# A change to a kernel

A Trainium2 kernel in Tile. Each change is traced through the code before it is run; then its result is given, and at the end why.

## The inputs

From the reference program:

~~~python
kernel_name = 'mk_flamingo_gated_d2_seqx_r4_61b352'
~~~

The reference program's inputs, by name, type and shape:

~~~text
x: float32 [4, 512, 512]
ctx_1024: float32 [4, 512, 256]
g_xattn: float32 [2]
g_ffn: float32 [2]
L0_xattn_Wq: float32 [128, 256]
L0_xattn_bq: float32 [128]
L0_xattn_Wk: float32 [128, 256]
L0_xattn_bk: float32 [128]
L0_ffn_pweight: float32 [512, 512, 4]
L0_ffn_nweight: float32 [512, 512, 4]
L0_ffn_exps: float32 [4]
L0_ffn_bexps: float32 [4]
L0_ffn_mask_weight: float32 [4]
L0_ffn_scale: float32 [1]
L0_ffn_pbias: float32 [512, 4]
L0_ffn_nbias: float32 [512, 4]
L0_ffn_biasscale: float32 [1]
L1_xattn_Wq: float32 [512, 2048]
L1_xattn_Wk: float32 [256, 2048]
L1_xattn_Wv: float32 [256, 2048]
L1_xattn_Wo: float32 [2048, 512]
L1_xattn_gq: float32 [128]
L1_xattn_gk: float32 [128]
L1_ffn_topk_idx: int32 [2, 256, 4]
L1_ffn_topk_weight: float32 [2, 256, 4]
L1_ffn_gate_weight: float32 [16, 352, 512]
L1_ffn_up_weight: float32 [16, 352, 512]
L1_ffn_down_weight: float32 [16, 512, 352]
~~~

## The kernel

This version passes the check below.

~~~python
import heapq
from contextlib import ExitStack
import concourse.bass as bass
import concourse.tile as tile
from concourse import mybir
from concourse.masks import make_identity
from concourse._compat import with_exitstack
F32 = mybir.dt.float32
I32 = mybir.dt.int32
AF = mybir.ActivationFunctionType
ALU = mybir.AluOpType
AX = mybir.AxisListType
P = 128
NB = 4
S = 512
DM = 512
CD = 256
D = 128
H = 16
G = 2
NG = H // G
NE = 16
FF = 352
TOPK = 4
NBITS = 4
NC = S // P
KC = DM // P
CC = CD // P
FCH = [(0, 128), (128, 128), (256, 96)]
NSLOT = 2 * NE - 1
SPILL = 1
TB = 32
NT = P // TB
EPS = 1e-5
STEP = float(2**NBITS - 1)
MAGIC = 12582912.0
SMALL = {}
_at = 0
for _name, _n in (
    ("g_xattn", 2), ("g_ffn", 2), ("exps", NBITS), ("bexps", NBITS), ("mask", NBITS),
    ("scale", 1), ("biasscale", 1), ("bq", 1), ("bk", 1), ("gq", 1), ("gk", 1),
    ("pbias", KC * NBITS), ("nbias", KC * NBITS), ("topw", NC * TOPK),
):
    SMALL[_name] = (_at, _at + _n)
    _at += _n
NSMALL = _at
@with_exitstack
def tile_gated_decoder(
    ctx: ExitStack,
    tc: tile.TileContext,
    x_d: bass.AP,
    ctxT_d: bass.AP,
    small_d: bass.AP,
    topi_d: bass.AP,
    wq0_d: bass.AP,
    wk0_d: bass.AP,
    pw_d: bass.AP,
    nw_d: bass.AP,
    wq1_d: bass.AP,
    wk1_d: bass.AP,
    wv1_d: bass.AP,
    wo1_d: bass.AP,
    gate_d: bass.AP,
    up_d: bass.AP,
    down_d: bass.AP,
    out_d: bass.AP,
):
    nc = tc.nc
    const = ctx.enter_context(tc.tile_pool(name="const", bufs=1))
    work = ctx.enter_context(tc.tile_pool(name="work", bufs=2))
    tiny = ctx.enter_context(tc.tile_pool(name="tiny", bufs=8))
    psum = ctx.enter_context(tc.tile_pool(name="psum", bufs=2, space=bass.MemoryType.PSUM))
    dram = ctx.enter_context(tc.tile_pool(name="dram", bufs=1, space=bass.MemoryType.DRAM))
    layer0 = ExitStack()
    pool0 = layer0.enter_context(tc.tile_pool(name="layer0", bufs=2))
    def ps(tag, bufs):
        return psum.tile([P, 512], F32, tag=tag, bufs=bufs, name=tag)
    def ps_a():
        return ps("psA", 3)
    def ps_s():
        return ps("psS", 2)
    def ps_t():
        return ps("psT", 2)
    def ps_o():
        return ps("psO", 1)
    def big():
        return work.tile([P, 4, 512], F32, tag="big", bufs=2, name="big")
    def lnt():
        return work.tile([P, KC, S], F32, tag="lnT", bufs=2, name="lnT")
    def row(tag, bufs):
        return work.tile([P, 512], F32, tag=tag, bufs=bufs, name=tag)
    def col(n, tag, bufs=8):
        return tiny.tile([P, n], F32, tag=tag, bufs=bufs, name=tag)
    x_sb = const.tile([P, NB * NC, DM], F32, name="x_sb")
    ctxT_v = ctxT_d.rearrange("(c p) t -> p c t", p=P)
    x_v = x_d.rearrange("(t p) d -> p t d", p=P)
    out_v = out_d.rearrange("(t p) d -> p t d", p=P)
    ctxs = {}
    def load_ctx(b):
        t = work.tile([P, CC, S], F32, tag="ctx", name="ctx")
        for c in range(CC):
            nc.sync.dma_start(t[:, c, :], ctxT_v[:, c, b * S : (b + 1) * S])
        ctxs[b] = t
    xTs = {}
    def load_x(b):
        nc.sync.dma_start(x_sb[:, b * NC : (b + 1) * NC, :], x_v[:, b * NC : (b + 1) * NC, :])
    wk_v = wk1_d.rearrange("(c p) n -> p c n", p=P)
    wv_v = wv1_d.rearrange("(c p) n -> p c n", p=P)
    GD = G * D
    groups = [(b, g) for b in range(NB) for g in range(NG)]
    wkv_of = {}
    def cols(m):
        g = groups[m][1]
        return slice(g * GD, (g + 1) * GD)
    def load_wkv(m):
        t = work.tile([P, CC, 2, GD], F32, tag="wkv", name="wkv")
        nc.sync.dma_start(t[:, :, 0, :], wk_v[:, :, cols(m)])
        nc.sync.dma_start(t[:, :, 1, :], wv_v[:, :, cols(m)])
        wkv_of[m] = t
    wqk0 = work.tile([P, G, DM], F32, tag="wo", name="wqk0")
    wq0, wk0 = (wqk0[:, a, 0 : CC * D].rearrange("p (c d) -> p c d", c=CC) for a in (0, 1))
    nc.sync.dma_start(wq0, wq0_d.rearrange("(c p) d -> p c d", p=P))
    load_ctx(0)
    nc.sync.dma_start(wk0, wk0_d.rearrange("(c p) d -> p c d", p=P))
    small = const.tile([P, NSMALL], F32, name="small")
    nc.sync.dma_start(small, small_d)
    load_wkv(0)
    load_x(0)
    load_ctx(1)
    topi = const.tile([P, NC * TOPK], I32, name="topi")
    ident = const.tile([P, P], F32, name="ident")
    make_identity(nc, ident)
    ones = const.tile([P, P], F32, name="ones")
    nc.gpsimd.memset(ones, 1.0)
    mhalf = const.tile([P, 16], F32, name="mhalf")
    nc.gpsimd.memset(mhalf, -0.5)
    same = const.tile([P, P], F32, name="same")
    nc.vector.tensor_reduce(
        same.rearrange("p (a r) -> p r a", r=TB)[:, :, 0],
        ident.rearrange("p (a r) -> p r a", r=TB), AX.X, ALU.add,
    )
    for a in range(1, P // TB):
        nc.vector.tensor_copy(same[:, a * TB : (a + 1) * TB], same[:, 0:TB])
    mine = const.tile([P, G * S // TB], F32, name="mine")
    nc.vector.tensor_reduce(
        mine[:, 0 : P // TB], ident.rearrange("p (a r) -> p a r", r=TB), AX.X, ALU.add
    )
    for c in range(1, G * NC):
        nc.vector.tensor_copy(mine[:, c * (P // TB) : (c + 1) * (P // TB)], mine[:, 0 : P // TB])
    def sm(name):
        lo, hi = SMALL[name]
        return small[:, lo:hi]
    tg = const.tile([P, 4], F32, name="tg")
    nc.scalar.activation(tg, small[:, 0:4], AF.Tanh)
    gqk = const.tile([P, 1], F32, name="gqk")
    nc.vector.tensor_scalar(gqk, sm("gq"), sm("gk"), -float(D) ** -0.5, ALU.mult, ALU.mult)
    def rsqrt(out, v, n):
        nc.gpsimd.tensor_tensor(out, v, mhalf[:, :n], ALU.pow)
    clock, pending, serial = [0], [], iter(range(1 << 30))
    def later(n, f):
        heapq.heappush(pending, (clock[0] + n, next(serial), f))
    def tick(n=1):
        clock[0] += n
        while pending and pending[0][0] <= clock[0]:
            heapq.heappop(pending)[2]()
    def rows_stats(b):
        stats = {}
        def chunk(c):
            if c == 0:
                stats["mv"] = tiny.tile([P, NC, 2], F32, tag="mv", name="mv")
            st = col(6, "st")
            nc.vector.bn_stats(st, x_sb[:, b * NC + c, :])
            nc.vector.bn_aggr(stats["mv"][:, c, :], st)
            if c == NC - 1:
                ve = col(NC, "ve")
                nc.vector.tensor_scalar(ve, stats["mv"][:, :, 1], EPS, None, ALU.add)
                stats["rs"] = col(NC, "rs")
                rsqrt(stats["rs"], ve, NC)
        return [lambda c=c: chunk(c) for c in range(NC)], stats
    def normalised(b, c, mv, rs):
        xn = row("y", 2)
        nc.vector.tensor_scalar(
            xn, x_sb[:, b * NC + c, :], mv[:, c, 0:1], rs[:, c : c + 1], ALU.subtract, ALU.mult
        )
        return xn
    def turned_rows(b, kept, make):
        pieces, stats = rows_stats(b)
        def chunk(c):
            if c == 0:
                kept[b] = make()
            xn = normalised(b, c, stats["mv"], stats["rs"])
            pt = ps_t()
            def turn():
                for k in range(KC):
                    nc.tensor.transpose(
                        pt[:, k * P : (k + 1) * P], xn[:, k * P : (k + 1) * P], ident
                    )
            later(3, turn)
            later(4, lambda: nc.scalar.copy(
                kept[b][:, :, c * P : (c + 1) * P], pt.rearrange("p (k q) -> p k q", k=KC)
            ))
        return pieces + [lambda c=c: chunk(c) for c in range(NC)]
    def turn_probs(e, tP, c):
        nc.vector.transpose(tP[:, :, c, :], e.rearrange("p (j r) -> p j r", r=TB))
    def move_probs(tP):
        pT = work.tile([P, NT, NC, P], F32, tag="big", bufs=2, name="big")
        for g in range(NT):
            for t in range(NT):
                nc.sync.dma_start(
                    pT[t * TB : (t + 1) * TB, g].rearrange("r j q -> r (j q)"),
                    tP[g * TB : (g + 1) * TB, t * NC : (t + 1) * NC].rearrange("r j c q -> r (j c q)"),
                )
        return pT
    def add_to_x(t, src, gate):
        nc.vector.scalar_tensor_tensor(x_sb[:, t, :], src, gate, x_sb[:, t, :], ALU.mult, ALU.add)
    qk0, es0, at0, gate0 = {}, {}, {}, {}
    def l0_heads(b, a):
        pp = ps_a()
        for c in range(CC):
            nc.tensor.matmul(
                pp, (wq0, wk0)[a][:, c, :], ctxs[b][:, c, :], start=(c == 0), stop=(c == CC - 1)
            )
            tick()
        qk0[b, a] = t = row("qT", 3)
        later(0, lambda: nc.scalar.activation(t, pp, AF.Identity, bias=sm(("bq", "bk")[a])))
    def l0_score(b, c):
        sc = ps_s()
        nc.tensor.matmul(sc, qk0[b, 0][:, c * P : (c + 1) * P], qk0[b, 1], start=True, stop=True)
        tick()
        den = col(1, "den")
        def top():
            nmax = col(1, "nmax")
            nc.vector.tensor_reduce(nmax, sc, AX.X, ALU.max, negate=True)
            es0[b, c] = row("prob", 3)
            nc.scalar.activation(es0[b, c], sc, AF.Exp, bias=nmax, accum_out=den)
        def share():
            rden = col(1, "rden")
            nc.vector.reciprocal(rden, den)
            nc.vector.tensor_scalar(es0[b, c], es0[b, c], rden, None, ALU.mult)
        later(0, top)
        later(2, share)
    def l0_turn(b, c):
        if c == 0:
            at0[b] = big()
        e, pt = es0.pop((b, c)), ps_t()
        for k in range(KC):
            nc.tensor.transpose(pt[:, k * P : (k + 1) * P], e[:, k * P : (k + 1) * P], ident)
        dst = at0[b][:, :, c * P : (c + 1) * P]
        copy = nc.vector.tensor_copy if c % 2 else nc.scalar.copy
        later(0, lambda: copy(dst, pt.rearrange("p (k q) -> p k q", k=KC)))
        tick(0.5)
    def l0_stats(b):
        pieces, stats = rows_stats(b)
        def gates():
            gate0[b] = gr = col(NC, "gr", 3)
            nc.vector.tensor_scalar(gr, stats["rs"], tg[:, 0:1], None, ALU.mult)
            gm = col(NC, "gm", 3)
            nc.vector.scalar_tensor_tensor(gm, stats["mv"][:, :, 0], -1.0, gr, ALU.mult, ALU.mult)
            for c in range(NC):
                x_c = x_sb[:, b * NC + c, :]
                later(c, lambda x_c=x_c, c=c: nc.scalar.activation(
                    x_c, x_c, AF.Identity, bias=gm[:, c : c + 1]
                ))
        return pieces[:-1] + [lambda: (pieces[-1](), later(3, gates))]
    def l0_rows(b, c):
        if c == 0:
            xTs[b] = lnt()
        pt = ps_t()
        for k in range(KC):
            nc.tensor.transpose(
                pt[:, k * P : (k + 1) * P], x_sb[:, b * NC + c, k * P : (k + 1) * P], ident
            )
        later(0, lambda: nc.scalar.copy(
            xTs[b][:, :, c * P : (c + 1) * P], pt.rearrange("p (k q) -> p k q", k=KC)
        ))
        tick(0.5)
    def l0_apply(b, c, amid):
        pp = ps_a()
        for k in range(KC):
            if k == KC // 2:
                amid()
            nc.tensor.matmul(
                pp, xTs[b][:, k, c * P : (c + 1) * P], at0[b][:, k, :], start=(k == 0), stop=(k == KC - 1)
            )
            tick()
        later(1, lambda: add_to_x(b * NC + c, pp, gate0[b][:, c : c + 1]))
    em = const.tile([P, NBITS], F32, name="em")
    nc.scalar.activation(em, sm("mask"), AF.Tanh, scale=0.5)
    nc.vector.tensor_scalar(em, em, 1.0, 0.25, ALU.add, ALU.mult)
    nc.vector.tensor_tensor(em, em, sm("exps"), ALU.mult)
    nc.vector.tensor_scalar(em, em, sm("scale"), None, ALU.mult)
    w0 = work.tile([P, KC, DM], F32, tag="tP", bufs=2, name="w0")
    pw_v = pw_d.rearrange("(c p) n o -> c p n o", p=P)
    nw_v = nw_d.rearrange("(c p) n o -> c p n o", p=P)
    HB = NBITS // 2
    def load_bits(i):
        c, n = divmod(i, 2)
        pw = pool0.tile([P, HB, DM], F32, tag="pw", name="pw")
        nw = pool0.tile([P, HB, DM], F32, tag="nw", name="nw")
        nc.sync.dma_start(pw, pw_v[c, :, n * HB : (n + 1) * HB, :])
        nc.sync.dma_start(nw, nw_v[c, :, n * HB : (n + 1) * HB, :])
        return pw, nw
    def weigh_bits(i):
        c, n = divmod(i, 2)
        pw, nw = bits[i]
        def add(j):
            bit = n * HB + j
            e = em[:, bit : bit + 1]
            if bit == 0:
                nc.vector.tensor_scalar(w0[:, c, :], pw[:, j, :], e, None, ALU.mult)
            else:
                nc.vector.scalar_tensor_tensor(
                    w0[:, c, :], pw[:, j, :], e, w0[:, c, :], ALU.mult, ALU.add
                )
        def more():
            if i + 2 < 2 * KC:
                bits[i + 2] = load_bits(i + 2)
        later(0, lambda: nc.scalar.activation(pw, pw, AF.Tanh, scale=0.5))
        later(3, lambda: nc.scalar.activation(nw, nw, AF.Tanh, scale=0.5))
        later(4, lambda: nc.gpsimd.tensor_tensor(pw, pw, nw, ALU.subtract))
        later(10, lambda: add(0))
        later(12, lambda: add(1))
        later(13, more)
    bits = {0: load_bits(0)}
    def layer0_attention():
        load_wkv(1)
        load_x(1)
        bits[1] = load_bits(1)
        load_x(2)
        load_x(3)
        nc.sync.dma_start(topi, topi_d)
        stats = l0_stats(0)
        l0_heads(0, 0)
        l0_heads(0, 1)
        for c in range(NC):
            keys_values(0, [c])
            l0_score(0, c)
            if c > 1:
                l0_rows(0, 2 * c - 4)
                l0_rows(0, 2 * c - 3)
            later(4, stats[c])
            if c > 1:
                l0_turn(0, c - 2)
        l0_heads(1, 0)
        l0_turn(0, 2)
        l0_heads(1, 1)
        load_ctx(3)
        l0_turn(0, 3)
        weigh_bits(0)
        route_on, bias_on = route(), bias_row()
        rows0 = [turned_rows(b, turned0, big) for b in range(NB)]
        for b in range(NB):
            stats = l0_stats(b + 1) if b + 1 < NB else None
            for c in range(NC):
                if c % 2 and 2 * b + (c + 1) // 2 < 2 * KC:
                    weigh_bits(2 * b + (c + 1) // 2)
                if b == 0 and c < 2:
                    keys_values(1, [2 * c, 2 * c + 1])
                if b == 0 and c == 1:
                    load_ctx(2)
                l0_apply(b, c, lambda: l0_score(b + 1, c) if b + 1 < NB else None)
                if b == 1:
                    later(3, lambda: next(bias_on, None))
                if b == NB - 2:
                    later(4, rows0[0][c])
                if b == NB - 1:
                    for f in (rows0[1][c], rows0[0][NC + c]):
                        later(2, f)
                    for j in range(2):
                        later(1 + j, lambda: next(route_on, None))
                    continue
                l0_rows(b + 1, c)
                later(2, stats[c])
                if c > 0:
                    l0_turn(b + 1, c - 1)
            if b + 2 < NB:
                l0_heads(b + 2, 0)
            if b + 1 < NB:
                l0_turn(b + 1, NC - 1)
            if b + 2 < NB:
                l0_heads(b + 2, 1)
                load_ctx(b)
        later(8, load_wq(0))
        load_wo(0)
        load_wo(1)
        first_rows = turned_rows(0, lx1, lnt)
        for b in range(NB - 1):
            for c in range(NC):
                linear(b, turned0[b], [c])
                for j in range(3):
                    later(1 + j, lambda: next(route_on, None))
                later(3, rows0[b + 1][NC + c])
                if b < NB - 2:
                    later(2, rows0[b + 2][c])
                if b == NB - 3:
                    later(4, first_rows[c])
                if b == NB - 2 and c < NC // 2:
                    for j in range(2):
                        later(2 * j, first_rows[NC + 2 * c + j])
        combine_rows(0)
        queries(0, 0)
        queries(0, 1)
        later(8, load_wq(1))
        linear(NB - 1, turned0[NB - 1], [0, 1])
    def bcast(ap, shape):
        return ap.to_broadcast(shape)
    tw = const.tile([P, NC * TOPK], F32, name="tw")
    nc.vector.tensor_scalar(tw, sm("topw"), tg[:, 3:4], 0.5, ALU.mult, ALU.mult)
    posi = const.tile([P, TOPK, NC], I32, name="posi")
    toki = const.tile([P, NC], I32, name="toki")
    rowi = const.tile([P, NSLOT], I32, name="rowi")
    wrow = const.tile([P, KC + len(FCH), NE], I32, name="wrow")
    over = const.tile([P, 1], I32, name="over")
    list_d = dram.tile([NSLOT * P, 1], I32, name="list_d")
    xn_d = dram.tile([S, DM], F32, name="xn_d")
    y_d = dram.tile([NSLOT * P, DM], F32, name="y_d")
    more_d = dram.tile([NSLOT * P, DM], F32, name="more_d")
    def route():
        def small_tile(shape, tag, dtype=F32):
            return pool0.tile(shape, dtype, tag=tag, bufs=1, name=tag)
        CE = [P, NC, NE]
        lower = small_tile([P, P], "lower")
        nc.gpsimd.affine_select(
            lower, ones, [[1, P]], ALU.is_gt, 0.0, base=0, channel_multiplier=-1
        )
        yield
        ei = small_tile([P, NE], "ei", I32)
        nc.gpsimd.iota(ei, [[1, NE]], base=0, channel_multiplier=0)
        ef = small_tile([P, NE], "ef")
        nc.vector.tensor_copy(ef, ei)
        yield
        nc.gpsimd.iota(toki, [[P, NC]], base=0, channel_multiplier=1)
        parti = small_tile([P, 1], "parti", I32)
        nc.gpsimd.iota(parti, [[0, 1]], base=0, channel_multiplier=1)
        partf = small_tile([P, 1], "partf")
        nc.vector.tensor_copy(partf, parti)
        yield
        zero = row("xgT", 1)
        nc.gpsimd.memset(zero, 0.0)
        blank = y_d[(NE + SPILL) * P :, :].rearrange("(s p) d -> p s d", p=P)
        nc.gpsimd.dma_start(blank, zero.unsqueeze(1).broadcast_to([P, NSLOT - NE - SPILL, DM]))
        none = small_tile([P, NSLOT], "none", I32)
        nc.gpsimd.memset(none, 0)
        nc.gpsimd.dma_start(list_d.rearrange("(p b) o -> p (b o)", p=P), none)
        yield
        idx = small_tile([P, NC * TOPK], "idx")
        nc.vector.tensor_copy(idx, topi)
        idx_v = idx.rearrange("p (c k) -> p c k", k=TOPK)
        ef_b = ef.unsqueeze(1).broadcast_to(CE)
        hit = work.tile([P, NT, G, NC, TB], F32, tag="tK", bufs=1, name="hit").rearrange(
            "p t g c r -> p (t g c r)"
        )[:, 0 : TOPK * NC * NE].rearrange("p (k c e) -> p k c e", k=TOPK, c=NC)
        for k in range(TOPK):
            nc.vector.tensor_tensor(
                hit[:, k], ef_b, idx_v[:, :, k].unsqueeze(2).broadcast_to(CE), ALU.is_equal
            )
        yield
        m = small_tile(CE, "m")
        nc.vector.tensor_tensor(m, hit[:, 0], hit[:, 1], ALU.max)
        nc.vector.tensor_tensor(m, m, hit[:, 2], ALU.max)
        nc.vector.tensor_tensor(m, m, hit[:, 3], ALU.max)
        mf = m.rearrange("p c e -> p (c e)")
        yield
        pr = ps_o()
        nc.tensor.matmul(pr[:, 0 : NC * NE], lower, mf, start=True, stop=True)
        nc.tensor.matmul(pr[:, NC * NE : 2 * NC * NE], ones, mf, start=True, stop=True)
        both = small_tile([P, 2, NC, NE], "both")
        nc.vector.tensor_copy(both.rearrange("p a c e -> p (a c e)"), pr[:, 0 : 2 * NC * NE])
        rank, n = both[:, 0], small_tile([P, NE], "n")
        nc.vector.tensor_copy(n, both[:, 1, 0])
        for c in range(1, NC):
            nc.vector.tensor_tensor(rank[:, c], rank[:, c], n, ALU.add)
            nc.vector.tensor_tensor(n, n, both[:, 1, c], ALU.add)
            yield
        yield
        extra = small_tile([P, NE], "extra")
        nc.vector.tensor_scalar(extra, n, P + 0.5, None, ALU.is_ge)
        for j in (2, 3):
            nc.vector.scalar_tensor_tensor(extra, n, j * P + 0.5, extra, ALU.is_ge, ALU.add)
        upto = extra
        for sh in (1, 2, 4, 8):
            nxt = small_tile([P, NE], f"upto{sh}")
            nc.vector.tensor_copy(nxt[:, 0:sh], upto[:, 0:sh])
            nc.vector.tensor_tensor(nxt[:, sh:], upto[:, sh:], upto[:, : NE - sh], ALU.add)
            yield
            upto = nxt
        nc.vector.tensor_copy(over, upto[:, NE - 1 : NE])
        yield
        blk = small_tile(CE, "blk")
        nc.vector.tensor_scalar(blk, rank, P - 0.5, None, ALU.is_ge)
        for j in (2, 3):
            nc.vector.scalar_tensor_tensor(blk, rank, j * P - 0.5, blk, ALU.is_ge, ALU.add)
        yield
        off = small_tile([P, NE], "off")
        nc.vector.tensor_tensor(off, upto, extra, ALU.subtract)
        nc.vector.tensor_tensor(off, off, ef, ALU.subtract)
        nc.vector.tensor_scalar(off, off, float(NE - 1), None, ALU.add)
        jump = small_tile(CE, "jump")
        nc.vector.tensor_tensor(jump, blk, off.unsqueeze(1).broadcast_to(CE), ALU.add)
        yield
        isover = small_tile(CE, "isover")
        nc.vector.tensor_scalar(isover, blk, 0.5, None, ALU.is_ge)
        nc.vector.tensor_tensor(jump, jump, isover, ALU.mult)
        nc.vector.tensor_tensor(jump, jump, blk, ALU.subtract)
        nc.vector.tensor_tensor(jump, jump, ef_b, ALU.add)
        yield
        pos = small_tile(CE, "pos")
        nc.vector.scalar_tensor_tensor(
            pos.rearrange("p c e -> p (c e)"), jump.rearrange("p c e -> p (c e)"), float(P),
            rank.rearrange("p c e -> p (c e)"), ALU.mult, ALU.add,
        )
        posf = small_tile([P, TOPK, NC], "posf")
        for k in range(TOPK):
            nc.vector.tensor_tensor(hit[:, k], hit[:, k], pos, ALU.mult)
            nc.vector.tensor_reduce(posf[:, k], hit[:, k], AX.X, ALU.add)
            yield
        nc.vector.tensor_copy(posi, posf)
        yield
        KE = [P, NE, NE]
        cmp = row("xgT", 1)[:, 0 : NE * NE].rearrange("p (k e) -> p k e", e=NE)
        nc.vector.tensor_tensor(
            cmp, upto.unsqueeze(1).broadcast_to(KE), ef.unsqueeze(2).broadcast_to(KE), ALU.is_le
        )
        yield
        oe = small_tile([P, NE], "oe")
        nc.vector.tensor_reduce(oe, cmp, AX.X, ALU.add)
        nc.vector.tensor_scalar(oe, oe, float(NE - 1), None, ALU.min)
        oer = small_tile([P, KC + len(FCH), NE], "oer")
        for k in range(KC + len(FCH)):
            size, at = (DM, k * P) if k < KC else (FF, (k - KC) * P)
            nc.vector.tensor_scalar(oer[:, k], oe, float(size), partf, ALU.mult, ALU.add)
            nc.vector.tensor_scalar(oer[:, k], oer[:, k], float(at), None, ALU.add)
            yield
        nc.vector.tensor_copy(wrow, oer)
    def list_rows():
        for k in range(TOPK):
            for c in range(NC):
                nc.gpsimd.indirect_dma_start(
                    out=list_d[:, :],
                    out_offset=bass.IndirectOffsetOnAxis(ap=posi[:, k, c : c + 1], axis=0),
                    in_=toki[:, c : c + 1],
                    in_offset=None,
                )
                yield
        nc.gpsimd.dma_start(rowi, list_d.rearrange("(b p) o -> p (b o)", p=P))
    brow, turned0 = [], {}
    def bias_row():
        db = const.tile([P, KC, NBITS], F32, name="db")
        dbf = db.rearrange("p c n -> p (c n)")
        nc.vector.tensor_tensor(dbf, sm("pbias"), sm("nbias"), ALU.subtract)
        bcol = const.tile([P, KC], F32, name="bcol")
        lo = SMALL["bexps"][0]
        nc.vector.tensor_scalar(bcol, db[:, :, 0], small[:, lo : lo + 1], None, ALU.mult)
        for n in range(1, NBITS):
            nc.vector.scalar_tensor_tensor(
                bcol, db[:, :, n], small[:, lo + n : lo + n + 1], bcol, ALU.mult, ALU.add
            )
        yield
        nc.vector.tensor_scalar(bcol, bcol, -1.0, 1.0, ALU.max, ALU.min)
        nc.vector.tensor_scalar(bcol, bcol, STEP, None, ALU.mult)
        nc.vector.tensor_scalar(bcol, bcol, MAGIC, None, ALU.add)
        nc.vector.tensor_scalar(bcol, bcol, MAGIC, None, ALU.subtract)
        nc.vector.tensor_scalar(bcol, bcol, 1.0 / STEP, sm("biasscale"), ALU.mult, ALU.mult)
        nc.vector.tensor_scalar(bcol, bcol, tg[:, 2:3], None, ALU.mult)
        yield
        pb = ps_o()
        for c in range(KC):
            bb = tiny.tile([P, P], F32, tag="bb", bufs=2, name="bb")
            nc.vector.tensor_scalar(bb, ones, bcol[:, c : c + 1], None, ALU.mult)
            nc.tensor.matmul(pb[:, c * P : (c + 1) * P], bb, ident, start=True, stop=True)
        yield
        brow.append(row("xg", 1))
        nc.vector.tensor_copy(brow[0], pb)
    def linear(b, lx, chunks):
        for c in chunks:
            t = b * NC + c
            nc.gpsimd.tensor_tensor(x_sb[:, t, :], x_sb[:, t, :], brow[0], ALU.add)
            pp = ps_a()
            for k in range(KC):
                nc.tensor.matmul(
                    pp, lx[:, k, c * P : (c + 1) * P], w0[:, k, :], start=(k == 0), stop=(k == KC - 1)
                )
                tick()
            later(1, lambda t=t, pp=pp: add_to_x(t, pp, tg[:, 2:3]))
    lx1 = {}
    wq_v = wq1_d.rearrange("(c p) n -> p c n", p=P)
    wo_v = wo1_d.rearrange("(h p) n -> p h n", p=P)
    wq_of, wo_of = {}, {}
    q_of, lxs_of, halves, rq_of, kn_of, k_of, v_of, o_of = {}, {}, {}, {}, {}, {}, {}, {}
    turned, moved, ends = {}, {}, {}
    n_heads = G * len(groups)
    HS, HK = S // 2, KC // 2
    def load_wq(m):
        w = work.tile([P, KC, GD], F32, tag="wq", bufs=1, name="wq")
        nc.sync.dma_start(w, wq_v[:, :, cols(m)])
        sums = work.tile([P, 3, HK, D], F32, tag="wqs", bufs=1, name="wqs")
        def quarter(h, a):
            return w[:, a * HK : (a + 1) * HK, h * D : (h + 1) * D]
        def combine():
            s1, s2, s4 = (sums[:, j] for j in range(3))
            s3 = quarter(1, 0)
            nc.gpsimd.tensor_tensor(s1, quarter(1, 0), quarter(1, 1), ALU.add)
            nc.gpsimd.tensor_tensor(s2, s1, quarter(0, 0), ALU.subtract)
            nc.gpsimd.tensor_tensor(s3, quarter(0, 0), s3, ALU.subtract)
            nc.gpsimd.tensor_tensor(s4, quarter(0, 1), s2, ALU.subtract)
            wq_of[m] = [quarter(0, 0), quarter(0, 1), s4, quarter(1, 1), s1, s2, s3]
        return combine
    def combine_rows(b):
        t = lx1[b]
        sums = work.tile([P, 3, HK, HS], F32, tag="lxs", bufs=1, name="lxs")
        def quarter(a, c):
            return t[:, a * HK : (a + 1) * HK, c * HS : (c + 1) * HS]
        t2, t3, t4 = (sums[:, j] for j in range(3))
        t1 = quarter(0, 1)
        nc.vector.tensor_tensor(t3, quarter(1, 1), quarter(0, 1), ALU.subtract)
        nc.vector.tensor_tensor(t1, quarter(0, 1), quarter(0, 0), ALU.subtract)
        nc.vector.tensor_tensor(t2, quarter(1, 1), t1, ALU.subtract)
        nc.vector.tensor_tensor(t4, quarter(1, 0), t2, ALU.subtract)
        lxs_of[b] = [quarter(0, 0), quarter(1, 0), quarter(1, 1), t4, t1, t2, t3]
    def load_wo(m):
        g = groups[m][1]
        t = work.tile([P, G, DM], F32, tag="wo", name="wo")
        nc.sync.dma_start(t, wo_v[:, g * G : (g + 1) * G, :])
        wo_of[m] = t
    def keys_values(m, chunks):
        b, wkv = groups[m][0], wkv_of[m]
        if m not in v_of:
            kn_of[m] = work.tile([P, NC, GD], F32, tag="kn", bufs=1, name="kn")
            v_of[m] = work.tile([P, NC, GD], F32, tag="v", bufs=3, name="v")
        kn, v = kn_of[m], v_of[m]
        def copies(c, pp):
            nc.scalar.copy(kn[:, c, :], pp[:, 0:GD])
            nc.scalar.copy(v[:, c, :], pp[:, GD : 2 * GD])
        for c in chunks:
            pp = ps_a()
            for k in range(CC):
                nc.tensor.matmul(
                    pp,
                    ctxs[b][:, k, c * P : (c + 1) * P],
                    wkv[:, k, :, :].rearrange("p a n -> p (a n)"),
                    start=(k == 0),
                    stop=(k == CC - 1),
                )
                tick()
            later(1, lambda c=c, pp=pp: copies(c, pp))
        if chunks[-1] < NC - 1:
            return
        st = {}
        def squares():
            st["kss"] = col(NC * G, "kss")
            sq = work.tile([P, NC, GD], F32, tag="sq", bufs=1, name="ksq")
            def chunk(c):
                for h in range(G):
                    at = slice(h * D, (h + 1) * D)
                    nc.scalar.activation(
                        sq[:, c, at], kn[:, c, at], AF.Square,
                        accum_out=st["kss"][:, c * G + h : c * G + h + 1],
                    )
            for c in range(NC):
                later(c, lambda c=c: chunk(c))
        def scale():
            kss = st["kss"]
            nc.vector.tensor_scalar(kss, kss, 1.0 / D, EPS, ALU.mult, ALU.add)
            rk = col(NC * G, "rk")
            rsqrt(rk, kss, NC * G)
            kn_v = kn.rearrange("p c (h d) -> p c h d", h=G)
            nc.gpsimd.tensor_tensor(
                kn_v, kn_v,
                rk.rearrange("p (c h) -> p c h", h=G).unsqueeze(3).broadcast_to([P, NC, G, D]),
                ALU.mult,
            )
        def turn():
            st["tK"] = work.tile([P, NT, G, NC, TB], F32, tag="tK", bufs=1, name="tK")
            for c in range(NC):
                nc.vector.transpose(
                    st["tK"][:, :, :, c, :].rearrange("p j h q -> p h j q"),
                    kn[:, c, :].rearrange("p (h j r) -> p h j r", h=G, r=TB),
                )
        def put_out():
            st["k_d"] = dram.tile([NT, TB, NT, G * P], F32, tag="k_d", bufs=2, name="k_d")
            nc.scalar.dma_start(
                st["k_d"].rearrange("t r j q -> (t r) (j q)"),
                st["tK"].rearrange("p j h c q -> p (j h c q)"),
            )
        def take_in():
            kT = work.tile([P, NT, G, P], F32, tag="kT", name="kT")
            for j in range(NT):
                nc.scalar.dma_start(
                    kT[j * TB : (j + 1) * TB].rearrange("r t h q -> r t (h q)"),
                    st["k_d"][:, :, j, :].rearrange("t r q -> r t q"),
                )
            k_of[m] = kT
        later(2, squares)
        later(6, scale)
        later(11, turn)
        later(14, put_out)
        later(18, take_in)
    def queries(m, part):
        ws, xs = wq_of[m], lxs_of[groups[m][0]]
        def product(j, out, start):
            for k in range(HK):
                nc.tensor.matmul(
                    out, ws[j][:, k, :], xs[j][:, k, :], start=start and k == 0, stop=k == HK - 1,
                    skip_group_check=True,
                )
                tick(0.5)
        if part == 0:
            px, py = ps_a(), ps_a()
            q_of[m] = q0, q1 = [row("qT", 3) for h in range(G)]
            u = row("u", 1)
            u2, u3 = u[:, 0:HS], u[:, HS:S]
            halves[m] = (px, py, u2, u3)
            def second():
                nc.scalar.copy(u2, px[:, 0:HS])
                nc.vector.tensor_tensor(u2, px[:, HS:S], u2, ALU.add)
            def fourth():
                nc.vector.tensor_tensor(u3, py[:, 0:HS], u2, ALU.add)
                nc.vector.tensor_tensor(q1[:, HS:S], py[:, HS:S], u3, ALU.add)
            product(0, px[:, 0:HS], True)
            product(5, px[:, HS:S], False)
            later(0, second)
            product(6, py[:, 0:HS], True)
            product(4, py[:, HS:S], False)
            later(0, fourth)
            return
        px, py, u2, u3 = halves.pop(m)
        q0, q1 = q_of[m]
        sq = work.tile([P, G, S], F32, tag="sq", bufs=1, name="sq")
        def upper():
            nc.scalar.copy(q0[:, 0:HS], px[:, 0:HS])
            nc.vector.tensor_tensor(q1[:, 0:HS], px[:, HS:S], u3, ALU.add)
        def lower():
            nc.vector.tensor_tensor(q0[:, HS:S], py[:, HS:S], u2, ALU.add)
            for h in (1, 0):
                nc.scalar.activation(sq[:, h, :], q_of[m][h], AF.Square)
            for h in (0, 1):
                nc.scalar.activation(q_of[m][h], q_of[m][h], AF.Identity, scale=gqk)
        product(1, px[:, 0:HS], False)
        product(3, px[:, HS:S], True)
        later(0, upper)
        product(2, py[:, HS:S], False)
        later(0, lower)
        n = G * S // TB
        st = {}
        def part():
            st["part"] = col(n, "part", 2)
            nc.vector.tensor_reduce(
                st["part"], sq.rearrange("p h (j r) -> p (h j) r", r=TB), AX.X, ALU.add,
                apply_transpose=True,
            )
        def total():
            st["pq"] = ps_t()
            nc.tensor.matmul(st["pq"][:, 0:n], same, st["part"], start=True, stop=True)
        def scale():
            own = col(n, "own", 2)
            nc.vector.tensor_tensor(own, st["pq"][:, 0:n], mine, ALU.mult)
            v = col(G * NC, "qss")
            nc.vector.tensor_reduce(v, own.rearrange("p (c a) -> p c a", a=NT), AX.X, ALU.add)
            nc.vector.tensor_scalar(v, v, 1.0 / D, EPS, ALU.mult, ALU.add)
            rq_of[m] = col(G * NC, "rq")
            rsqrt(rq_of[m], v, G * NC)
        later(2, part)
        later(8, total)
        later(9, scale)
    def scores(i, c):
        m, h = divmod(i, G)
        sc = ps_s()
        nc.tensor.matmul(
            sc, q_of[m][h][:, c * P : (c + 1) * P], k_of[m][:, :, h, :], start=True, stop=True
        )
        st = {}
        def top():
            scale = rq_of[m][:, h * NC + c : h * NC + c + 1]
            st["e"] = row("prob", 3)
            st["den"] = col(1, "den")
            e, x, top = st["e"], sc, col(1, "top")
            if i == n_heads - 1:
                e = e.rearrange("p (k t r) -> p k t r", k=NC, r=TB)
                x = sc.rearrange("p (t k r) -> p k t r", t=NT, r=TB)
            nc.vector.tensor_scalar(e, x, scale, 3.0e38, ALU.mult, ALU.min, accum_out=top)
            nc.scalar.activation(
                st["e"], st["e"], AF.Exp, bias=top, scale=-1.0, accum_out=st["den"]
            )
        def share():
            rden = col(1, "rden")
            nc.vector.reciprocal(rden, st["den"])
            nc.vector.tensor_scalar(st["e"], st["e"], rden, None, ALU.mult)
        def turn():
            if i == n_heads - 1:
                ends[c] = st["e"]
                return
            if c == 0:
                turned[i] = work.tile([P, S // TB, NC, TB], F32, tag="tP", bufs=2, name="tP")
            turn_probs(st["e"], turned[i], c)
            if c == NC - 1:
                moved[i] = move_probs(turned.pop(i))
        tick()
        later(0, top)
        later(2, share)
        later(3, turn)
    def values(i):
        m, h = divmod(i, G)
        if h == 0:
            o_of[m] = work.tile([P, G, S], F32, tag="oT", name="oT")
        v, oT, pT = v_of[m], o_of[m], moved.pop(i)
        po = ps_o()
        for k in range(NC):
            nc.tensor.matmul(
                po, v[:, k, h * D : (h + 1) * D], pT[:, :, k, :], start=(k == 0), stop=(k == NC - 1)
            )
            tick()
        def copy():
            nc.scalar.copy(
                oT[:, h, :].rearrange("p (c g r) -> p c g r", c=NC, r=TB),
                po.rearrange("p (g c r) -> p c g r", c=NC, r=TB),
            )
        later(0, copy)
    def end_turn(c):
        if c == 0:
            ends["pT"] = big()
        e, pt = ends.pop(c), ps_t()
        for k in range(NC):
            nc.tensor.transpose(pt[:, k * P : (k + 1) * P], e[:, k * P : (k + 1) * P], ident)
        tick(0.5)
        dst = ends["pT"][:, :, c * P : (c + 1) * P]
        copy = nc.scalar.copy if c % 2 else nc.vector.tensor_copy
        later(0, lambda: copy(dst, pt.rearrange("p (k q) -> p k q", k=NC)))
    def end_values(c):
        m, h = divmod(n_heads - 1, G)
        po = ps_a()
        for k in range(NC):
            nc.tensor.matmul(
                po[:, 0:P], v_of[m][:, k, h * D : (h + 1) * D],
                ends["pT"][:, k, c * P : (c + 1) * P], start=(k == 0), stop=(k == NC - 1),
            )
        tick(1)
        later(0, lambda: nc.scalar.copy(o_of[m][:, h, c * P : (c + 1) * P], po[:, 0:P]))
    def project(m, chunks):
        b, g = groups[m]
        oT, wo = o_of[m], wo_of[m]
        def add(t, pp):
            add_to_x(t, pp, tg[:, 1:2])
            if g == NG - 1 and b > 0:
                nc.sync.dma_start(out_v[:, t, :], x_sb[:, t, :])
        for c in chunks:
            pp = (ps_a, ps_o, ps_t, ps_a)[c]()
            for j in range(G):
                nc.tensor.matmul(
                    pp, oT[:, j, c * P : (c + 1) * P], wo[:, j, :], start=(j == 0), stop=(j == G - 1)
                )
                tick()
            later(1, lambda t=b * NC + c, pp=pp: add(t, pp))
    gate_v = gate_d.rearrange("e i n -> (e i) n")
    up_v = up_d.rearrange("e i n -> (e i) n")
    down_v = down_d.rearrange("e i n -> (e i) n")
    def moe_rows():
        pieces, stats = rows_stats(0)
        def chunk(c):
            xn = normalised(0, c, stats["mv"], stats["rs"])
            later(1, lambda: nc.sync.dma_start(xn_d[c * P : (c + 1) * P, :], xn))
        return pieces + [lambda c=c: chunk(c) for c in range(NC)]
    def gather(out, table, k, s):
        nc.gpsimd.indirect_dma_start(
            out=out,
            out_offset=None,
            in_=table,
            in_offset=bass.IndirectOffsetOnAxis(
                ap=wrow[: out.shape[0], k, s - NE : s - NE + 1], axis=0
            ),
        )
    def load_hidden(s):
        gu = moe.tile([P, 2, KC, FF], F32, tag="gu", name="gu")
        if s < NE:
            nc.sync.dma_start(gu[:, 0], gate_d[s].rearrange("(c p) n -> p c n", p=P))
            nc.sync.dma_start(gu[:, 1], up_d[s].rearrange("(c p) n -> p c n", p=P))
        else:
            for k in range(KC):
                gather(gu[:, 0, k, :], gate_v, k, s)
                gather(gu[:, 1, k, :], up_v, k, s)
        blocks.setdefault(s, {})["gu"] = gu
    def load_down(s):
        dn = moe.tile([P, len(FCH), DM], F32, tag="dn", name="dn")
        if s < NE:
            nc.sync.dma_start(dn[:, 0:2, :], down_d[s, 0:256, :].rearrange("(c p) n -> p c n", p=P))
            nc.sync.dma_start(dn[:96, 2, :], down_d[s, 256:352, :])
        else:
            for f, (_, n) in enumerate(FCH):
                gather(dn[:n, f, :], down_v, KC + f, s)
        blocks.setdefault(s, {})["dn"] = dn
    def load_rows(s):
        xg = row("xg", 1)
        nc.gpsimd.indirect_dma_start(
            out=xg,
            out_offset=None,
            in_=xn_d[:, :],
            in_offset=bass.IndirectOffsetOnAxis(ap=rowi[:, s : s + 1], axis=0),
        )
        blocks.setdefault(s, {})["xg"] = xg
    def rows_T(st):
        pt = ps_t()
        for k in range(KC):
            nc.tensor.transpose(pt[:, k * P : (k + 1) * P], st["xg"][:, k * P : (k + 1) * P], ident)
        st["xgT"] = row("xgT", 1)
        nc.scalar.copy(st["xgT"], pt)
    def hidden(st, a):
        st[a] = ps_a()
        for k in range(KC):
            nc.tensor.matmul(
                st[a][:, :FF], st["xgT"][:, k * P : (k + 1) * P], st["gu"][:, a, k, :],
                start=(k == 0), stop=(k == KC - 1),
            )
            tick(0.7)
    def gate(st):
        hh = moe.tile([P, FF], F32, tag="hh", name="hh")
        nc.scalar.activation(hh, st[0][:, :FF], AF.Tanh, scale=0.5)
        nc.vector.scalar_tensor_tensor(hh, hh, 1.0, st[0][:, :FF], ALU.add, ALU.mult)
        st["hh"] = hh
    def gated(st):
        nc.vector.tensor_tensor(st["hh"], st["hh"], st[1][:, :FF], ALU.mult)
    def hidden_T(st):
        pt = ps_t()
        for f, (lo, n) in enumerate(FCH):
            nc.tensor.transpose(pt[:n, f * P : (f + 1) * P], st["hh"][:, lo : lo + n], ident)
        hT = moe.tile([P, len(FCH) * P], F32, tag="hT", name="hT")
        nc.scalar.copy(hT[:, 0 : 2 * P], pt[:, 0 : 2 * P])
        nc.scalar.copy(hT[:96, 2 * P :], pt[:96, 2 * P : 3 * P])
        st["hT"] = hT
    def down(st):
        st["py"] = ps_a()
        for f, (_, n) in enumerate(FCH):
            nc.tensor.matmul(
                st["py"], st["hT"][:n, f * P : (f + 1) * P], st["dn"][:n, f, :],
                start=(f == 0), stop=(f == len(FCH) - 1),
            )
            tick()
    def keep_rows(s, st, table):
        y = row("y", 2)
        nc.vector.tensor_copy(y, st["py"])
        nc.sync.dma_start(table[s * P : (s + 1) * P, :], y)
    def further(s):
        with tc.If(n_over[0] > s - NE):
            load_hidden(s)
            load_down(s)
            load_rows(s)
            st = blocks[s]
            rows_T(st)
            hidden(st, 0)
            gate(st)
            hidden(st, 1)
            gated(st)
            hidden_T(st)
            down(st)
            keep_rows(s, st, more_d)
            if s + 1 < NSLOT:
                further(s + 1)
    def spill():
        with tc.If(n_over[0] > SPILL):
            zero = row("xgT", 1)
            nc.vector.memset(zero, 0.0)
            nc.sync.dma_start(
                more_d.rearrange("(s p) d -> p s d", p=P),
                zero.unsqueeze(1).broadcast_to([P, NSLOT, DM]),
            )
            further(NE + SPILL)
            for c in range(NC):
                for k in range(TOPK):
                    add_to_x(c, rows_of(more_d, c, k), tw[:, c * TOPK + k : c * TOPK + k + 1])
                nc.sync.dma_start(out_v[:, c, :], x_sb[:, c, :])
    def rows_of(table, c, k):
        yg = row("y", 2)
        nc.gpsimd.indirect_dma_start(
            out=yg,
            out_offset=None,
            in_=table[:, :],
            in_offset=bass.IndirectOffsetOnAxis(ap=posi[:, k, c : c + 1], axis=0),
        )
        return yg
    def add_row(c, k):
        yg = rows_of(y_d, c, k)
        def add():
            add_to_x(c, yg, tw[:, c * TOPK + k : c * TOPK + k + 1])
            if k == TOPK - 1:
                nc.sync.dma_start(out_v[:, c, :], x_sb[:, c, :])
        later(10, add)
    n_over, blocks = [], {}
    def count_over():
        n_over.append(nc.values_load(over[0:1, 0:1], min_val=0, max_val=NE - 1))
    def block_work(s, then):
        st = lambda: blocks[s]
        work_of = {
            (0, 0): [lambda: rows_T(st())],
            (0, 1): [lambda: hidden(st(), 0), lambda: later(1, lambda: gate(st()))],
            (0, 2): [lambda: hidden(st(), 1), lambda: later(1, lambda: gated(st()))],
            (1, 0): [lambda: hidden_T(st())],
            (1, 2): [lambda: down(st()), lambda: later(1, lambda: keep_rows(s, st(), y_d))],
        }
        if then is not None:
            work_of[0, 3] = [lambda: load_hidden(then)]
            work_of[1, 1] = [lambda: load_rows(then)]
            work_of[1, 3] = [lambda: load_down(then)]
        return work_of
    extra = {}
    def put(i, quarter, *fs):
        extra.setdefault((i, quarter), []).extend(fs)
    first = (NG + 3) * G
    last = first + 2 * (NE + SPILL)
    order = list(range(NE, NE + SPILL)) + list(range(NE))
    put(2, 3, lambda: load_hidden(order[0]))
    put(4, 3, lambda: load_down(order[0]))
    list_on = list_rows()
    for j in range(NC * TOPK + 1):
        put(2 + j // 2, j % 2 * 2, lambda: next(list_on, None))
    for j, f in enumerate(moe_rows()):
        put(first - 3 + j // 4, j % 4, f)
    put(first - 1, 0, lambda: load_rows(order[0]))
    for j, s in enumerate(order):
        for (i, quarter), fs in block_work(s, order[j + 1] if s != order[-1] else None).items():
            put(first + 2 * j + i, quarter, *fs)
    put(last, 3, count_over)
    for c in range(NC):
        for k in range(TOPK):
            put(last + 1 + c, k, lambda c=c, k=k: add_row(c, k))
    for b in range(1, NB):
        i = (b - 1) * NG * G + NG
        for j, f in enumerate(turned_rows(b, lx1, lnt)):
            put(i + j // NC * (1 + j % NC), 3 if j >= NC else j, f)
        put(b * NG * G - 2, 1, lambda b=b: combine_rows(b))
        if b > 1:
            put(i, 3, lambda b=b: load_ctx(b))
    n, M = G * len(groups), len(groups)
    manual = ctx.enter_context(ExitStack())
    manual.enter_context(tc.manual_schedule())
    layer0_attention()
    layer0.close()
    moe = ctx.enter_context(tc.tile_pool(name="moe", bufs=1))
    for c in (2, 3):
        put(0, c - 1, lambda c=c: linear(NB - 1, turned0[NB - 1], [c]))
    def step(i):
        m, h = divmod(i, G)
        pieces = [[], [], [], []]
        if i >= G:
            pieces[0 if h else 2].append(lambda: values(i - G))
        if i == n - 1:
            pieces[1].append(lambda: project(m - 1, [0, 1]))
            pieces[2] += [lambda: project(m - 1, [2, 3]), lambda: end_turn(0)]
            pieces[3] += [lambda: values(i - 1), lambda: end_turn(1)]
            pieces[3] += [lambda: end_values(0), lambda: end_turn(2), lambda: end_values(1)]
            pieces[3] += [lambda: project(m, [0]), lambda: end_turn(3), lambda: end_values(2)]
            pieces[3] += [lambda: project(m, [1]), lambda: end_values(3)]
            pieces[3] += [lambda: project(m, [2]), lambda: project(m, [3])]
        if h == 0:
            if 0 < m < M - 1:
                pieces[0].append(lambda: keys_values(m + 1, [0, 1]))
                pieces[1].append(lambda: keys_values(m + 1, [2, 3]))
            if m + 2 < M:
                pieces[2].append(lambda: load_wkv(m + 2))
            if m + 1 < M:
                pieces[3].append(lambda: queries(m + 1, 0))
        elif i < n - 1:
            if m + 1 < M:
                pieces[1].append(lambda: queries(m + 1, 1))
            if m + 2 < M:
                pieces[2].append(lambda: later(6, load_wq(m + 2)))
            if m > 0:
                pieces[2].append(lambda: project(m - 1, [0, 1]))
                pieces[3].append(lambda: project(m - 1, [2, 3]))
                if m + 1 < M:
                    pieces[3].append(lambda: later(2, lambda: load_wo(m + 1)))
            else:
                pieces[3].append(lambda: tick(8))
        for quarter in range(4):
            if i < n:
                scores(i, quarter)
            more = extra.get((i, quarter), [])
            for f in more + pieces[quarter] if h and quarter == 2 else pieces[quarter] + more:
                f()
    for i in range(n):
        step(i)
    tick(20)
    manual.close()
    spill()
def _arrange(inputs):
    import numpy as np
    a = {k: np.asarray(v) for k, v in inputs.items()}
    def all_partitions(v):
        return np.broadcast_to(v.reshape(1, -1), (P, v.size))
    def on_partitions(v, chunks):
        return v.reshape(chunks, P, -1).transpose(1, 0, 2).reshape(P, -1)
    rep = {
        "g_xattn": a["g_xattn"], "g_ffn": a["g_ffn"], "exps": a["L0_ffn_exps"],
        "bexps": a["L0_ffn_bexps"], "mask": a["L0_ffn_mask_weight"], "scale": a["L0_ffn_scale"],
        "biasscale": a["L0_ffn_biasscale"],
    }
    parts = {k: all_partitions(v) for k, v in rep.items()}
    parts["bq"] = a["L0_xattn_bq"].reshape(P, 1)
    parts["bk"] = a["L0_xattn_bk"].reshape(P, 1)
    parts["gq"] = a["L1_xattn_gq"].reshape(P, 1)
    parts["gk"] = a["L1_xattn_gk"].reshape(P, 1)
    parts["pbias"] = on_partitions(a["L0_ffn_pbias"], KC)
    parts["nbias"] = on_partitions(a["L0_ffn_nbias"], KC)
    parts["topw"] = on_partitions(a["L1_ffn_topk_weight"].reshape(NC * P, TOPK), NC)
    arrays = {
        "x": a["x"].reshape(NB * S, DM),
        "ctxT": a["ctx_1024"].reshape(NB * S, CD).T,
        "small": np.concatenate([parts[k] for k in SMALL], axis=1),
        "topi": on_partitions(a["L1_ffn_topk_idx"].reshape(NC * P, TOPK), NC),
        "wq0": a["L0_xattn_Wq"].T,
        "wk0": a["L0_xattn_Wk"].T,
        "pw": a["L0_ffn_pweight"].transpose(1, 2, 0),
        "nw": a["L0_ffn_nweight"].transpose(1, 2, 0),
        "wq1": a["L1_xattn_Wq"],
        "wk1": a["L1_xattn_Wk"],
        "wv1": a["L1_xattn_Wv"],
        "wo1": a["L1_xattn_Wo"],
        "gate": a["L1_ffn_gate_weight"].transpose(0, 2, 1),
        "up": a["L1_ffn_up_weight"].transpose(0, 2, 1),
        "down": a["L1_ffn_down_weight"].transpose(0, 2, 1),
    }
    return {k: np.ascontiguousarray(v) for k, v in arrays.items()}
def kernel(**inputs):
    import concourse.bacc as _bacc
    from concourse.bass_utils import run_bass_kernel_spmd as _run
    nc = _bacc.Bacc("TRN2", target_bir_lowering=False, num_devices=1)
    arrays, args = {}, []
    for name, a in _arrange(inputs).items():
        arrays[f"in_{name}_dram"] = a
        args.append(
            nc.dram_tensor(
                f"in_{name}_dram", a.shape, mybir.dt.from_np(a.dtype), kind="ExternalInput"
            ).ap()
        )
    args.append(nc.dram_tensor("out_0_dram", (NB * S, DM), F32, kind="ExternalOutput").ap())
    with tile.TileContext(nc) as tc:
        tile_gated_decoder(tc, *args)
    r = _run(nc, [arrays], core_ids=[0])
    return r.results[0]["out_0_dram"].reshape(NB, S, DM)
~~~

## The check

Each version is built for the chip and then run in the instruction-level simulator with its race detector on. The run must end, and the outputs must be finite and agree with the reference within bounds. A version can fail by a data race, a semaphore race, a deadlock, NaN or inf, wrong values, a read of memory that it has not written, or a refusal by the build. The simulator fills memory that was never written with NaN and refuses most reads of bytes that still belong to an earlier tile. Tile gives a tile its slot at its first write; tiles of one tag take their slots in the order in which the code first writes them, while other ready work may be reordered; a deadlock over slots is found when the kernel is built. The race detector takes semaphore waits and drains, with what follows from them, as order. Queue order serves between TensorE's matmuls and transposes, except in the row-tile case below; on another engine it does not order a compute instruction's write after an earlier compute instruction's read, whatever the distance. It also counts as data races, when nothing orders them, two engines on one PSUM bank and 32-partition quadrant, reads included; two matmuls from different row tiles of one tiling mode into one bank and quadrant; and two Pool instructions in which different Q7 cores both read or both write the same 16 partitions, the cores being counted from each operand's start partition. A wait on an engine's compute instruction covers its earlier compute instructions. Most reads of SBUF or PSUM bytes last written under another tensor's name are refused, padding included.

## Change 1, to the kernel above

~~~diff
--- before.py
+++ after.py
@@ -784,7 +784,7 @@
         def share():
             rden = col(1, "rden")
             nc.vector.reciprocal(rden, st["den"])
-            nc.vector.tensor_scalar(st["e"], st["e"], rden, None, ALU.mult)
+            nc.gpsimd.tensor_tensor(st["e"], st["e"], rden.broadcast_to([P, S]), ALU.mult)
         def turn():
             if i == n_heads - 1:
                 ends[c] = st["e"]
@@ -797,7 +797,7 @@
         tick()
         later(0, top)
         later(2, share)
-        later(3, turn)
+        later(4, turn)
     def values(i):
         m, h = divmod(i, G)
         if h == 0:
~~~

### Trace

1. The diff, hunk by hunk.
- Hunk 1, `share` in `scores`: the in-place scaling of `st["e"]` (tag "prob", 3 slots, [128, 512] fp32, SBUF) by `rden` (tag "rden", [128, 1], SBUF) moves from VectorE to a GpSimd `tensor_tensor` with `rden.broadcast_to([P, S])`.
- Hunk 2: `later(3, turn)` becomes `later(4, turn)`. This touches the emission time of `turn_probs`, `turned` (tag "tP"), `moved[i]` (tag "big") and `ends[c]`.

2. Is hunk 1 legal? The Trainium skill, "GPSIMD Engine Reference", states that GpSimd has no PSUM access; both operands are SBUF. All operands start at partition 0 and span 128, so each Q7 core keeps its own 16 partitions in every Pool instruction nearby. A step-0 free dimension on GpSimd already builds in `rk...broadcast_to([P, NC, G, D])`. `rden` is written by `nc.vector.reciprocal(rden, st["den"])` on the line before, and Tile derives the waits from traced accesses. No new tile is allocated.

3. Hunk 2 matters because `later` and `tick` run while the kernel is built: `turn` fires once `clock[0]` reaches T+4, T being the clock after the `tick()` in `scores`. Two consumers pop its products: `moved.pop(i)` in `values` and `ends.pop(c)` in `end_turn`. A pop before `turn` fires raises KeyError.

4. Constants: NG = 8, M = 32, n = 64. Ticks: `scores` 1, `values` 4, `project` 2 per chunk, `keys_values` 2 per chunk, `queries` part 0 is 4 × 2 × 0.5 = 4, part 1 is 3, `end_turn` 0.5, `end_values` 1.

5. Is `moved[i-2]` ready? `values(i-2)` runs in step i, with all of step i-1 in between, and its four `scores` calls alone give 4 ticks. So `turn(i-2, 3)` has fired by the end of `scores(i-1, 3)`. This holds for i = 2, 33 and 63.

6. Step 63 (m = 31, h = 1), with T0 the clock after `scores(63, 0)`:
- q0: `values(61)` brings the clock to T0+4; `turn` for c=0 fires, setting `ends[0]`.
- q1: T1 = T0+5, `project(30, [0, 1])` to T0+9; `ends[1]` is due at T0+9 and fires.
- q2: T2 = T0+10, `project(30, [2, 3])` to T0+14; `ends[2]` fires. `end_turn(0)` finds its entry; clock T0+14.5.
- q3: T3 = T0+15.5, `values(62)` to T3+4; `ends[3]` fires on the last tick (`<=`), well before `end_turn(3)`.
- `moved[62]`: `turn(62, 3)` is due by T0+3, before `values(62)`.
No pop misses.

7. Is `share` still before `turn`? It is due at T+2 against T+4, so the transpose is traced after the scaling and waits on the Pool instruction.

8. Can "prob" (3 slots) cycle? The tile for c+3 is first written in `top` (due at T(c+3)) and needs the transpose of c emitted earlier on VectorE, since both run there under `manual_schedule`. `later(0, top)` is pushed after the tick, so it fires at the next tick, T(c+3)+0.5 at the earliest. `turn(c)` is due at T(c)+4. A heap inversion needs T(c+3) < T(c)+4, meaning three quarters with no ticks besides `scores`.

9. Ticks in pieces, q0 to q3:
- i=0: 0, 0, 0, 4 (`keys_values` needs m > 0, `values` needs i ≥ 2).
- i=1: 0, 3, 0, 8.
- i=62 (m=31, h=0): 0, 0, 4, 0.
- i=61: 4, 3, 4, 4. Middle steps are similarly filled.
Step 62 and its neighbours: every window of three quarters holds a 4.

10. Step 0 appears bare, but `put(0, c - 1, ... linear(NB - 1, ..., [c]))` for c = 2, 3 adds 4 ticks each to q1 and q2, correcting step 9 to 0, 4, 4, 4. So T3 = T0+11, far beyond T0+4. Windows across steps 0/1 and 1/2 hold 4, 3 or 8 ticks. No inversion occurs.

11. Last head: tiles `ends[0..2]` fill all three slots, and `top` for c=3 needs `ends[0]` released. `end_turn(0)` is emitted in q2, before `scores(63, 3)`. Slot 0 previously held earlier tiles, whose turns fired by T0+3.

12. Does the later `move_probs` cycle on "big" (2 slots)? `moved[i]` needs `values(i-2)` emitted, which happens in step i q0 or q2, before `turn(i, 3)`. At i=0, `turned0[3]` is last read by `linear` in q2, before `turn(0, 3)`. `ends["pT"]` follows `values(61)`. For "tP", `turned[0]` takes the free slot beside `w0`; `turned[1]` comes in step 1, after `linear` ends. Pool's new waits point only at earlier-emitted VectorE and ScalarE work.

13. Values: e × 1/den in fp32, the same product as before.

14. Forecast: no fault found. The riskiest new access is the VectorE transpose of `st["e"]` after the Pool write, together with reuse of the "prob" slots. `later(2, share)` before `later(4, turn)` orders the first, and the `linear` pieces in step 0 keep the second from inverting. The version should pass.

Verdict before the run: it passes the check (chance of passing: 88 in 100).

### Result

The version deadlocked.

~~~text
DeadlockException: Deadlock detected!
Tile y_9799 (needed by I-9802, InstDMACopy from kernel.py::971) is waiting for a slot of tag 'y' (without tag= or offset=, a tile's tag is its name) of pool 'work' (bufs=2); all of that tag's slots are held by y_9758, y_9787.
Tile psS_9909 (needed by I-9910, InstMatmult from kernel.py::768) is waiting for a slot of tag 'psS' (without tag= or offset=, a tile's tag is its name) of pool 'psum' (bufs=2); all of that tag's slots are held by psS_9824, psS_9879.
If the tiles on a line above must be live at the same time, raise bufs= for their tag or give some of them another tag.
  line 1133, in kernel: with tile.TileContext(nc) as tc:
~~~

## Why change 1 failed

Another version passed the same check. Against the failing version:

~~~diff
--- before.py
+++ after.py
@@ -981,7 +981,7 @@
             add_to_x(c, yg, tw[:, c * TOPK + k : c * TOPK + k + 1])
             if k == TOPK - 1:
                 nc.sync.dma_start(out_v[:, c, :], x_sb[:, c, :])
-        later(10, add)
+        later(6, add)
     n_over, blocks = [], {}
     def count_over():
         n_over.append(nc.values_load(over[0:1, 0:1], min_val=0, max_val=NE - 1))
~~~

The cause is a slot cycle on tag "y" (`row("y", 2)`) through the GpSimd and VectorE queues.

`add_row` runs in steps 57 to 60 (`last` = 56). In step 57, take clock 0 at `add_row(0, 0)`:
- `add_row(0, 1)` comes at 4 and `scores(57, 2)` at 5.
- `more + pieces[quarter] if h and quarter == 2` emits the third `nc.gpsimd.indirect_dma_start` at 5, likely I-9802.
- That gather needs the first `yg` slot, freed by `add_to_x` on VectorE at 10 (`later(10, add)`).
- The new Pool multiply is emitted at 7, behind the gather.
- `turn_probs` on VectorE, at 9, waits for that multiply and stands before the add.

The psS line likely follows, since later `top` calls stall on VectorE.

Each engine's order is fixed here by `tc.manual_schedule()`, under which it issues its instructions in the order written; the rest comes from the Trainium skill. "PSUM — Partial Sum Buffer" states that the VectorE and GpSimd queues are FIFO, and "DMA: Bandwidth & Descriptors" that a DMA's wait is taken on the issuing sequencer. The passing kernel has the same blocked gather, but its scaling ran on VectorE, so nothing ahead of the add waited on Pool work behind the gather.

`later(6, add)` emits the add at 6, before the transpose at 9, and step 59 has the same spacing: a real cure.

On a chip. The build stops while the instructions are being ordered, so no program exists and nothing reaches a chip.

The trace in hindsight. No step visited `add_row` or tag "y". Step 12 closed with "Pool's new waits point only at earlier-emitted VectorE and ScalarE work." That covers what the new multiply waits for, but it assumed that nothing ahead of it in the GpSimd queue waits on later-emitted work. Step 7 had already noted that the transpose "waits on the Pool instruction", and no step listed the Pool neighbours of that instruction.

The printed code showed the fault. `rows_of` issues its gather from GpSimd into `row("y", 2)`, `later(10, add)` delays the release, and `put(last + 1 + c, k, ...)` places a gather in every quarter of steps 57 to 60. Counting ticks in step 57 gives gathers at 0, 4 and 5, the multiply at 7, the transpose at 9 and the first add at 10.

The tick counts of steps 5 to 11 hold on recount. Step 14, "no fault found", was false.

To carry over. When an instruction moves to another engine under `manual_schedule`, list what stands ahead of it in the new queue, DMAs included. For each entry that waits on a pool slot, check by tick count that the release is emitted before any consumer of the moved instruction on the releasing engine.
